# A change to a kernel

A Trainium2 kernel in raw Bass. Each change is traced through the code before it is run; then its result is given, and at the end why.

## The inputs

From the reference program:

~~~python
kernel_name = 'mk_prb_d4_jaxref_r8_775e81'
~~~

The reference program's inputs, by name, type and shape:

~~~text
L0_attn_inputs: float32 [16, 256, 128]
L0_attn_W_in: float32 [128, 512]
L0_attn_K_conv: float32 [4, 1, 256]
L0_attn_b_conv: float32 [256]
L0_attn_W_x: float32 [128, 96]
L0_attn_W_dt: float32 [64, 256]
L0_attn_b_dt: float32 [256]
L0_attn_A_log: float32 [256, 16]
L0_attn_D: float32 [256]
L0_attn_W_out: float32 [256, 128]
L0_attn_b_out: float32 [128]
L0_ffn_norm_weight: float32 [128]
L0_ffn_router_weight: float32 [16, 128]
L0_ffn_router_bias: float32 [16]
L0_ffn_fc1_weight: float32 [12, 512, 128]
L0_ffn_fc1_bias: float32 [12, 512]
L0_ffn_fc2_weight: float32 [12, 128, 512]
L0_ffn_fc2_bias: float32 [12, 128]
L0_ffn_constant_vectors: float32 [2, 128]
L1_attn_Wq: float32 [128, 128]
L1_attn_bq: float32 [128]
L1_attn_Wk: float32 [128, 128]
L1_attn_bk: float32 [128]
L1_attn_Wv: float32 [128, 128]
L1_attn_bv: float32 [128]
L1_attn_Wo: float32 [128, 128]
L1_attn_bo: float32 [128]
L1_ffn_w1: float32 [8, 352, 128]
L1_ffn_w2: float32 [8, 128, 352]
L1_ffn_w3: float32 [8, 352, 128]
L1_ffn_new_w1: float32 [1, 352, 128]
L1_ffn_new_w2: float32 [1, 128, 352]
L1_ffn_new_w3: float32 [1, 352, 128]
L1_ffn_gate_weight: float32 [8, 128]
L1_ffn_new_gate_weight: float32 [1, 128]
L1_ffn_gate_bias: float32 [1]
L2_attn_w_qkv: float32 [128, 384]
L2_attn_b_qkv: float32 [384]
L2_attn_a_q: float32 [8, 16]
L2_attn_b_q: float32 [16, 8]
L2_attn_a_v: float32 [8, 16]
L2_attn_b_v: float32 [16, 8]
L2_attn_w_proj: float32 [128, 128]
L2_attn_b_proj: float32 [128]
L2_ffn_ln_g: float32 [128]
L2_ffn_ln_b: float32 [128]
L2_ffn_attn_w: float32 [128, 128]
L2_ffn_attn_b: float32 [128]
L2_ffn_gate_w: float32 [128, 8]
L2_ffn_w1: float32 [8, 128, 512]
L2_ffn_b1: float32 [8, 512]
L2_ffn_w2: float32 [8, 512, 128]
L2_ffn_b2: float32 [8, 128]
L2_ffn_next_w: float32 [128, 128]
L2_ffn_next_b: float32 [128]
L3_attn_ln_g: float32 [128]
L3_attn_ln_b: float32 [128]
L3_attn_W_in: float32 [128, 640]
L3_attn_b_in: float32 [640]
L3_attn_W_out: float32 [256, 128]
L3_attn_b_out: float32 [128]
L3_attn_gamma_q: float32 [128]
L3_attn_beta_q: float32 [128]
L3_attn_gamma_k: float32 [128]
L3_attn_beta_k: float32 [128]
L3_ffn_wg: float32 [128, 8]
L3_ffn_w1: float32 [8, 128, 512]
L3_ffn_b1: float32 [8, 512]
L3_ffn_w2: float32 [8, 512, 128]
L3_ffn_b2: float32 [8, 128]
~~~

## The kernel

This version passes the check below. Parts that the changes do not touch are left out, as marked.

~~~python
from collections import namedtuple
from contextlib import ExitStack, contextmanager
import concourse.bass as bass
from concourse import mybir
F32 = mybir.dt.float32
BF16 = mybir.dt.bfloat16
I32 = mybir.dt.int32
ALU = mybir.AluOpType
ACT = mybir.ActivationFunctionType
AX_X = mybir.AxisListType.X
P = 128
D = 128
BATCH, T = 16, 256
N = BATCH * T
NT = N // P
QT = T // P
# ... lines 17 to 46 left out
def section(nc, title, *names):
    sems = [nc.alloc_semaphore(f"{title}_{n}") for n in names]
# ... lines 49 to 54 left out
def rows(ap):
    return ap.rearrange("p a b -> p (a b)")
# ... lines 57 to 76 left out
def normalise(nc, g, title, src, dst, dst_t, scale_col=None, bias_col=None, pool_job=None,
# ... lines 78 to 80 left out
    with section(nc, title, "cols_in", "stats_done", "aggr_done", "var_ready", "std_ready", "rstd_step", "xn_ready",
# ... lines 82 to 92 left out
        second_row = second is not None and second.row is not None
# ... lines 94 to 99 left out
        with nc.Block() as block:
            @block.sync
            def _(sp):
                nonlocal n_cols
                for c, col in enumerate((scale_col, bias_col)):
                    if col is not None:
                        sp.dma_start(cols[:, c:c + 1], col).then_inc(s.cols_in, 16)
                        n_cols += 16
                if router is not None:
                    sp.dma_start(W[:], router).then_inc(s.router_in, 16)
                if router_scale is not None:
# ... lines 111 to 115 left out
                if disp is not None:
# ... lines 117 to 125 left out
            def _(dve):
# ... lines 127 to 146 left out
                if router_scale is not None:
# ... lines 148 to 163 left out
            def _(pe):
# ... lines 165 to 170 left out
                if router_scale is not None:
                    pe.wait_ge(s.router_scaled, 1)
                elif router is not None:
                    pe.wait_ge(s.router_in, 16)
                for i in range(NT):
# ... lines 176 to 180 left out
                    if i % G == G - 1:
                        ins.then_inc(s.turned, 1)
                        if router is not None and b >= 2:
                            logits(b - 2)
                if router is not None:
# ... lines 186 to 189 left out
            def _(act):
# ... lines 191 to 199 left out
                for b in range(NT // G):
                    act.wait_ge(s.turned, b + 1)
                    to = dst_t[:, b * G * P:(b + 1) * G * P]
                    if scale_col is not None:
                        nc.scalar.activation(to, g.ps[:, b % LB, :], ACT.Identity, scale=cols[:, 0:1],
# ... lines 205 to 226 left out
def mamba_front(nc, g, t, u, gate_d, delta, bc3, r, disp, ybuf, scattered, f):
# ... lines 228 to 235 left out
    with section(nc, "front", *ROUTE, "xz_ready", "gate_ready", "gate_out0", "gate_out1", "act_done", "biased",
# ... lines 237 to 246 left out
        with ExitStack() as early:
            job = routing(nc, g, s, lambda name, shape, dt=F32: early.enter_context(
                nc.sbuf_tensor(f"route0_{name}", shape, dt)), t, "route0", E0, 2, CAP0, FIRST_MLP0, r, banks=(4, 5),
                scale=r.r2[:])
# ... lines 251 to 262 left out
        with nc.Block() as block:
# ... lines 264 to 287 left out
            def _(pe):
                def chunk(ch):
# ... lines 290 to 292 left out
                    elif ch == BESIDE + 1:
                        pe.wait_ge(s.act_done, BATCH)
# ... lines 295 to 310 left out
                for b in range(BATCH):
                    p, at = b % 2, b * T
# ... lines 313 to 318 left out
                    if b >= 2:
                        pe.wait_ge(s.act_done, b - 1)
                    for c in range(DC):
                        for i, (k, shift) in enumerate(SHIFTS):
                            lo, hi = max(0, -shift), T - max(0, shift)
                            nc.tensor.matmul(g.ps[:, 2 * p, c * T + lo:c * T + hi], f.wk[:, k, c * P:(c + 1) * P],
                                             g.xn_t[:, at + lo + shift:at + hi + shift], start=(i == 0),
                                             stop=(i == len(SHIFTS) - 1))
                    for c in range(DC):
                        ins = nc.tensor.matmul(g.ps[:, 2 * p + 1, c * T:(c + 1) * T],
                                               f.w[:, DI + c * P:DI + (c + 1) * P],
                                               g.xn_t[:, at:at + T], start=True, stop=True)
# ... lines 331 to 338 left out
            def _(act):
# ... lines 340 to 349 left out
                def exponent(ch):
                    act.wait_ge(s.abs_done, ch + 1)
                    nc.scalar.activation(e[:, :, cols(ch)], e[:, :, cols(ch)], ACT.Exp,
                                         scale=-1.0).then_inc(s.exp_done, 1)
                nc.scalar.preload_act_table(ACT.Silu)
                act.wait_ge(r.bias_in, 32)
                for b in range(BATCH):
# ... lines 357 to 366 left out
                    nc.scalar.activation(rows(gate[:, p]), g.ps[:, 2 * p + 1, :], ACT.Silu).then_inc(s.gate_ready, 1)
# ... lines 368 to 370 left out
                    ins.then_inc(s.act_done, 1)
# ... lines 372 to 430 left out
                give(BESIDE + 1)
                take(BESIDE + 2)
                give(BESIDE + 2)
                dve.wait_ge(s.neg_a, 1)
                nc.vector.tensor_scalar(f.a_neg[:], f.a_neg[:], -1.0, None, ALU.mult).then_inc(s.neg_a, 1)
                for ch in range(NCH):
                    dve.wait_ge(s.ln_done, ch + 1)
                    d = delta[:, :, cols(ch)]
                    nc.vector.scalar_tensor_tensor(out=d, in0=d, scalar=0.0, in1=e[:, :, cols(ch)],
                                                   op0=ALU.max, op1=ALU.add).then_inc(s.delta_done, 1)
def state_selection(nc, pool, sel, filled):
    nc.gpsimd.memset(sel[:], 0.0).then_inc(filled, 1)
    pool.wait_ge(filled, 1)
    for q in range(3):
        v = sel[2 * DS * q:2 * DS * (q + 1), :]
        nc.gpsimd.affine_select(out=v, in_=v, compare_op=ALU.not_equal, fill=1.0, base=0,
                                pattern=[[-1, 2 * DS]], channel_multiplier=1).then_inc(filled, 1)
        pool.wait_ge(filled, q + 2)
def mamba_scan(nc, g, t, u, gate_d, delta, bc3, sel, disp, ybuf, r, scattered, f):
    PAIRS = DS // 2
    NQ = BATCH * PAIRS
    NU = NQ * DC
    DA, C_BANK, E0_BANK, BO, Y_BANK, E1_BANK = 0, 3, 4, 5, 6, 7
    RING = 3
    NE, CT = E0 - FIRST_MLP0, CAP0 // P
    W2, B1, B2, WN = FC * P, 2 * FC * P, 2 * FC * P + FC, 2 * FC * P + FC + D
    FIRST, SPACING = 1, 6
    TURN, UP0, UP1, DOWN0, DOWN1 = 0, 2, 4, 6, 7
    A_TURN, A_UP0, A_UP1 = 2, 4, 6
    GRP, SLOTS = 4, 4
    NGRP = NT // GRP
    Q_GATHER = FIRST + SPACING * (NE - 1) + 11
    Q_LAST = NQ - 3
    names = [f"gathered{j}" for j in range(NGRP)]
# ... lines 465 to 471 stand in the diff
        du = s.sb("du", [P, 2, DC, T])
        hc = s.sb("hc", [P, RING, 2, T])
        yg = s.sb("yg", [P, DC, T])
        gate = s.sb("gate", [P, 2, DC, T])
        o_sb = s.sb("o_sb", [P, QT, D])
        ew = s.sb("ew", [P, 2, WN])
        exin = s.sb("exin", [P, 2, CT, D])
        ext = s.sb("ext", [P, CAP0])
        eht = s.sb("eht", [P, FC, CAP0])
        eyo = s.sb("eyo", [P, CT, D])
        free = g.xn_t[:].rearrange("p (k n t) -> p k n t", n=2, t=T)
# ... lines 483 to 488 stand in the diff
        def row(i):
            return sel[:, i:i + 1].to_broadcast([3 * 2 * DS, P])
        def phase(q, offset):
            e, rest = divmod(q - FIRST - offset, SPACING)
            return e if rest == 0 and 0 <= e < NE else None
        def due(q):
# ... lines 495 to 500 stand in the diff
                def load_gate(b):
                    if b >= 2:
                        sp.wait_ge(s.yg_ready, b - 1)
                    sp.dma_start(gate[:, b % 2], gate_d[:, :, b * T:(b + 1) * T]).then_inc(gate_in[b % 2], 16)
                def load_weights(e):
                    if e >= 2:
                        sp.wait_ge(s.y_ready, e - 1)
                    sp.dma_start(ew[:, e % 2], t["f0_packed"][e]).then_inc(ew_in[e % 2], 16)
                def load_tokens(e):
                    if e >= 2:
                        sp.wait_ge(s.turned, e - 1)
                    sp.dma_start(exin[:, e % 2], disp[e * CAP0:(e + 1) * CAP0, :].rearrange("(t p) d -> p t d", p=P)
                                 ).then_inc(ex_in[e % 2], 16)
                def store_result(e):
                    sp.wait_ge(s.y_out, e + 1)
                    sp.dma_start(ybuf[e * CAP0:(e + 1) * CAP0, :].rearrange("(t p) d -> p t d", p=P),
                                 eyo[:]).then_inc(s.stored, 16)
                load_gate(0)
                load_gate(1)
                load_weights(0)
                load_weights(1)
                sp.wait_ge(scattered, 2 * NT * 16)
                load_tokens(0)
                load_tokens(1)
                for q in range(NQ):
                    b, pr = divmod(q, PAIRS)
                    e = phase(q, TURN + 1)
                    if e is not None and e + 2 < NE:
                        load_tokens(e + 2)
                    e = phase(q, DOWN1 + 2)
                    if e is not None:
                        store_result(e)
                        if e + 2 < NE:
                            load_weights(e + 2)
                    if b >= 1 and pr == 2 and b + 1 < BATCH:
                        load_gate(b + 1)
            @block.gpsimd
            def _(pool):
                nc.gpsimd.memset(exp_centre[:], EXP_CENTRE).then_inc(s.zeroed, 1)
                def inputs(b):
                    to = slice(b * T, (b + 1) * T)
                    nc.gpsimd.tensor_tensor(du[:, b % 2], delta[:, :, to], u[:, :, to], ALU.mult).then_inc(s.du_ready, 1)
                def skip_term(b):
                    if b >= 1:
                        pool.wait_ge(s.skip_used, b)
                    for c in range(DC):
                        ins = nc.gpsimd.tensor_scalar(skip[:, c, :], u[:, c, b * T:(b + 1) * T], d_col[:, c:c + 1], None,
                                                      ALU.mult)
                    ins.then_inc(s.skip_made, 1)
                def fetch(n):
                    i, k = divmod(n, 2)
                    j = i // GRP
# ... lines 553 to 559 stand in the diff
                inputs(0)
                skip_term(0)
                for q in range(NQ):
                    b, pr = divmod(q, PAIRS)
                    if pr == 0:
                        pool.wait_ge(s.du_ready, b + 1)
                    pool.wait_ge(s.b_copied, q + 1)
                    for c in range(DC):
                        i = q * DC + c
                        if i >= RING:
                            pool.wait_ge(s.scan_done, i - RING + 1)
                        nc.gpsimd.tensor_tensor(bu[:, i % RING], b_sb[:, q % 2],
                                                du[:, b % 2, c:c + 1, :].to_broadcast([P, 2, T]),
                                                ALU.mult).then_inc(s.bu_made, 1)
                    if pr == 3 and b + 1 < BATCH:
                        inputs(b + 1)
                    if pr == 5 and b + 1 < BATCH:
                        skip_term(b + 1)
                    for n in range(due(q - 1), due(q)):
                        fetch(n)
            @block.tensor
            def _(pe):
                def spread_b(q):
                    if q >= NQ:
                        return
                    b, pr = divmod(q, PAIRS)
                    if q >= 1:
                        pe.wait_ge(s.b_copied, q)
                    if b >= 1 and pr == 4:
                        pe.wait_ge(s.o_taken, b)
                    for n in range(2):
                        ins = nc.tensor.matmul(bank(BO)[:, n, :], row(2 * pr + n), bc3[:, b * T:(b + 1) * T],
                                               start=True, stop=True)
                    ins.then_inc(s.b_ready, 1)
# ... lines 594 to 601 left out
                def skip_term(b):
# ... lines 603 to 605 left out
                    nc.tensor.matmul(g.ps[:, Y_BANK, :], g.ident[:], rows(skip[:]), start=True,
                                     stop=False).then_inc(s.skip_used, 1)
                def sum_states(i):
                    q, c = divmod(i, DC)
                    pe.wait_ge(s.hc_ready, i + 1)
                    for n in range(2):
                        ins = nc.tensor.matmul(bank(Y_BANK)[:, c, :], g.ident[:], hc[:, i % RING, n, :], start=False,
                                               stop=(i % (PAIRS * DC) == PAIRS * DC - 1 and n == 1))
                    ins.then_inc(s.sum_done, 1)
                def project(b, ahead):
                    pe.wait_ge(s.yg_ready, b + 1)
                    if ahead < NQ:
                        pe.wait_ge(s.b_copied, ahead)
                    for k in range(QT):
                        for c in range(DC):
                            ins = nc.tensor.matmul(g.ps[:, BO, k * D:(k + 1) * D], yg[:, c, k * P:(k + 1) * P],
                                                   w_out[:, c, :], start=(c == 0), stop=(c == DC - 1))
                    ins.then_inc(s.o_ready, 1)
                def expert(q, part):
                    for half, offset in ((0, DOWN0), (1, DOWN1)):
                        e = phase(q, offset)
                        if e is None:
                            continue
                        pe.wait_ge(s.act_done, (e + 1) * FC)
                        i = 2 * half + part
                        out = g.ps[:, E1_BANK, i * D:(i + 1) * D]
                        for f in range(FC):
                            nc.tensor.matmul(out, eht[:, f, i * P:(i + 1) * P],
                                             ew[:, e % 2, W2 + f * P:W2 + (f + 1) * P], start=(f == 0), stop=False)
                        ins = nc.tensor.matmul(out, g.ident[:, 0:1].to_broadcast([P, P]), ew[:, e % 2, B2:B2 + D],
                                               start=False, stop=True)
                        if i == CT - 1:
                            ins.then_inc(s.y_ready, 1)
                    for half, offset in ((0, UP0), (1, UP1)):
                        e = phase(q, offset)
                        if e is None:
                            continue
# ... lines 643 to 654 stand in the diff
                        pe.wait_ge(ex_in[e % 2], (e // 2 + 1) * 16)
                        if e >= 1:
                            pe.wait_ge(s.act_done, e * FC)
                        for i in range(CT):
                            ins = nc.tensor.transpose(g.ps[:, E0_BANK, i * P:(i + 1) * P], exin[:, e % 2, i, :],
                                                      g.ident[:])
                        ins.then_inc(s.turned, 1)
                spread_b(0)
                spread_b(1)
                for q in range(NQ):
                    b, pr = divmod(q, PAIRS)
                    spread_c(q)
                    if q >= 1:
                        sum_states(2 * q - 1)
                    if b >= 1 and pr == 3:
                        spread_b(q + 1)
                    elif not (b >= 1 and pr == 2):
                        spread_b(q + 2)
                    expert(q, 0)
                    if pr == 0:
                        skip_term(b)
                    sum_states(2 * q)
                    if b >= 1 and pr == 2:
                        project(b - 1, q + 2)
                    if b >= 1 and pr == 3:
                        spread_b(q + 2)
                    expert(q, 1)
                sum_states(NU - 1)
                project(BATCH - 1, NQ)
            @block.scalar
            def _(act):
                act.wait_ge(s.zeroed, 2)
                def decay(i):
                    q, c = divmod(i, DC)
                    b, pr = divmod(q, PAIRS)
                    if i >= RING:
                        act.wait_ge(s.scan_done, i - RING + 1)
                    for n in range(2):
                        state = 2 * pr + n
                        ins = nc.scalar.activation(bank(DA + i % RING)[:, n, 1:T], delta[:, c, b * T + 1:(b + 1) * T],
                                                   ACT.Exp, scale=a_neg[:, c, state:state + 1], bias=exp_centre[:])
                    ins.then_inc(s.da_ready, 1)
                def copy_b(q):
                    if q >= NQ:
                        return
                    act.wait_ge(s.b_ready, q + 1)
                    if q >= 2:
                        act.wait_ge(s.bu_made, (q - 1) * DC)
                    nc.scalar.copy(rows(b_sb[:, q % 2]), g.ps[:, BO, :]).then_inc(s.b_copied, 1)
                def take_out(b):
                    act.wait_ge(s.o_ready, b + 1)
                    if b >= 1:
                        act.wait_ge(s.x_done, b)
                    nc.scalar.copy(rows(o_sb[:]), g.ps[:, BO, 0:QT * D]).then_inc(s.o_taken, 1)
                def expert(q):
                    e = phase(q, A_TURN)
                    if e is not None:
                        act.wait_ge(s.turned, e + 1)
                        if e >= 1:
                            act.wait_ge(s.h_ready, e * FC)
                        nc.scalar.copy(ext[:], g.ps[:, E0_BANK, :]).then_inc(s.xt_ready, 1)
                    for half, offset in ((0, A_UP0), (1, A_UP1)):
# ... lines 717 to 739 stand in the diff
                v = nc.vector
                v.memset(g.ps[:, DA:DA + RING, :].rearrange("p k (n t) -> p (k n) t", t=T)[:, :, 0:1], 0.0
                         ).then_inc(s.zeroed, 1)
                def unit(i):
                    q, c = divmod(i, DC)
                    dve.wait_ge(s.da_ready, i + 1)
                    dve.wait_ge(s.bu_made, i + 1)
                    v.tensor_tensor_scan(rows(h[:, i % 2]), g.ps[:, DA + i % RING, :], rows(bu[:, i % RING]), 0.0,
                                         ALU.mult, ALU.add).then_inc(s.scan_done, 1)
                    dve.wait_ge(s.scan_done, i + 1)
                    dve.wait_ge(s.c_ready, q + 1)
                    if i >= RING:
                        dve.wait_ge(s.sum_done, i - RING + 1)
                    v.tensor_tensor(hc[:, i % RING], h[:, i % 2], bank(C_BANK), ALU.mult).then_inc(s.hc_ready, 1)
                def gated(b):
                    dve.wait_ge(s.sum_done, (b + 1) * PAIRS * DC)
                    dve.wait_ge(gate_in[b % 2], (b // 2 + 1) * 16)
                    if b >= 1:
                        dve.wait_ge(s.o_ready, b)
                    v.tensor_tensor(yg[:], bank(Y_BANK), gate[:, b % 2], ALU.mult).then_inc(s.yg_ready, 1)
                def add(b):
                    dve.wait_ge(s.o_taken, b + 1)
                    xs = g.x[:, b * QT:(b + 1) * QT, :]
                    v.tensor_tensor(xs, xs, o_sb[:], ALU.add).then_inc(s.x_done, 1)
                def take_result(e):
                    dve.wait_ge(s.y_ready, e + 1)
# ... lines 766 to 795 stand in the diff
        pace(i)
        for k in range(top):
            pool.indirect_dma_start(disp, bass.IndirectOffsetOnAxis(ap=r.scat_i[:, k, i:i + 1], axis=0),
                                    src[:, i, :], None, bounds_check=disp.shape[0] - 1,
                                    oob_is_err=False).then_inc(done, 16)
    pool.wait_ge(done, 16 * (tiles[-1] + 1) * top)
ROUTE = ("r_in", "r_iota", "r_step", "r_shift", "r_exp", "r_chosen", "r_pos", "r_placed", "r_done")
def routing(nc, g, s, sb, t, title, n_exp, top, cap, first, r, banks=(1, 2), scale=None):
    E, K = n_exp, top
    LB, (POS, TOT) = 7, banks
    biased = title in ("route0", "route1")
    bias = r.bias if title == "route0" else sb("bias", [P, E])
    rev = sb("rev", [P, E])
    lg = sb("lg", [P, NT, E])
    p = sb("p", [P, NT, E])
    tmp = sb("tmp", [P, NT, E])
    oh = sb("onehot", [P, K, NT, E])
    chosen = sb("chosen", [P, NT, E], BF16)
    mx = sb("mx", [P, NT])
    val = sb("val", [P, K, NT])
    rm = sb("rm", [P, K, NT])
    sm = sb("sm", [P, NT])
    tot = sb("tot", [P, E, NT])
    inc = sb("inc", [P, E, NT])
    cont = sb("cont", [P, E, NT])
    pos = sb("pos", [P, NT, E])
    slot = sb("slot", [P, K, NT])
    keep = sb("keep", [P, K, NT])
    scat = sb("scat", [P, K, NT])
    cnt = sb("cnt", [P, E])
    cnt_i = sb("cnt_i", [P, E], I32)
    n_tiles = sb("n_tiles", [P, E])
    ends = sb("ends", [P, E])
    ones_e = sb("ones_e", [P, E])
    jot = sb("jot", [1, TILES1])
# ... lines 831 to 846 left out
    def scalar(act):
        act.wait_ge(s.r_shift, 1)
        if title == "route0":
            nc.scalar.activation(val[:, 0, :], sm[:], ACT.Tanh, scale=0.5)
            nc.scalar.activation(val[:, 1, :], sm[:], ACT.Tanh, scale=-0.5).then_inc(s.r_exp, 1)
# ... lines 852 to 858 left out
    def vector_choice(dve):
# ... lines 860 to 872 left out
        if scale is not None:
            c.step(v.tensor_tensor(lg[:], lps, per_token(scale), ALU.mult))
# ... lines 875 to 907 left out
    def vector_place(dve):
# ... lines 909 to 912 left out
        c.step(v.tensor_tensor_scan(rows(inc[:]), rows(cont[:]), rows(tot[:]), 0.0, ALU.mult, ALU.add))
# ... lines 914 to 916 left out
        if cap is None:
# ... lines 918 to 931 left out
        if cap is None:
# ... lines 933 to 1017 left out
def grouped(nc, g, s, sb, disp, ybuf, r, w13, w2):
# ... lines 1019 to 1026 left out
    x_in, stored = (s.x_in0, s.x_in1), (s.stored0, s.stored1)
# ... lines 1028 to 1033 left out
    def tensor(pe):
# ... lines 1035 to 1039 left out
        def transpose(j):
# ... lines 1041 to 1043 left out
            if j >= 4:
                pe.wait_ge(s.y_out, j - 3)
            nc.tensor.transpose(g.ps[:, 4 * (j % 2), 0:P], xin[:, j % 2, :], g.ident[:]).then_inc(s.turned, 1)
        def up(j):
# ... lines 1048 to 1053 left out
            for m in range(2):
                ins = nc.tensor.matmul(g.ps[:, 4 * p + 1 + m, 0:H1], xt[:, p, :],
                                       rows(w13[:, bass.ds(expert[j], 1), m * H1:(m + 1) * H1]), start=True, stop=True)
# ... lines 1057 to 1065 left out
        def down(j):
# ... lines 1067 to 1070 left out
            if j >= 2:
                pe.wait_ge(s.y_out, j - 1)
            for c, (lo, n) in enumerate(H1_CUTS):
                ins = nc.tensor.matmul(g.ps[:, 4 * p, P:2 * P], ht[0:n, p, c, :],
                                       rows(w2[0:n, bass.ds(expert[j], 1), c * D:(c + 1) * D]),
                                       start=(c == 0), stop=(c == NH - 1))
            ins.then_inc(s.y_ready, 1)
# ... lines 1078 to 1089 left out
        pe.wait_ge(s.y_out, NJ)
    def scalar(act):
# ... lines 1092 to 1100 left out
        for j in range(NJ):
            silu(j + 1)
            act.wait_ge(s.ht_turned, j + 1)
            if j >= 2:
                act.wait_ge(s.y_ready, j - 1)
# ... lines 1106 to 1108 left out
    def vector(dve):
# ... lines 1110 to 1122 left out
        def give(j):
# ... lines 1124 to 1126 left out
            dve.wait_ge(s.y_ready, j + 1)
            if j >= 2:
                dve.wait_ge(stored[p], j // 2 * 16)
            nc.vector.tensor_copy(yo[:, p, :], g.ps[:, 4 * p, P:2 * P]).then_inc(s.y_out, 1)
# ... lines 1131 to 1139 left out
    def gpsimd(pool):
        for j in range(NJ):
            pool.wait_ge(s.y_out, j + 1)
            pool.dma_start(ybuf[j * P:(j + 1) * P, :], yo[:, j % 2, :]).then_inc(stored[j % 2], 16)
        for p in range(2):
            pool.wait_ge(stored[p], len(range(p, NJ, 2)) * 16)
# ... lines 1146 to 1182 left out
def layer3(nc, g, t, out):
    with ExitStack() as c:
# ... lines 1185 to 1190 left out
        r.r2 = c.enter_context(nc.sbuf_tensor("factor3", [P, NT], F32))
        r.row = None
        gated_and_experts(nc, g, t, out, disp, ybuf, r)
def gated_and_experts(nc, g, t, out, disp, ybuf, r):
# ... lines 1195 to 1198 left out
    CT, WIDE = CAP3 // P, 3 * P
    W2, B1, B2, WN = FC * P, 2 * FC * P, 2 * FC * P + FC, 2 * FC * P + FC + D
    FIRST = 26
    GRP = 4
    NGRP = NT // GRP
    Q_GATHER = FIRST + NC + 1
    S_BANK, U_BANK, Z_BANK, V_BANK, O_BANK, TY_BANK, H_BANK = 0, 1, 2, 3, 4, 5, 6
    names = [f"gathered{j}" for j in range(NGRP)]
    with section(nc, "gau", *ROUTE, *names, "w_in", "xs_ready", "turned", "xt_ready",
                 "z_ready", "u_ready", "v_ready", "z_done", "u_done", "v_done", "vb_done", "scaled", "qk_ready",
                 "s_ready", "relu_done", "a_ready", "o_ready", "g_ready", "f_ready", "f_taken", "x_step", "scattered",
                 "ex_in0", "ex_in1", "ew_in0", "ew_in1", "e_turned", "ext_ready", "h_ready", "act_done", "y_ready",
                 "y_out", "stored0", "stored1", "combined", "out_done") as s:
# ... lines 1212 to 1220 left out
        ew = s.sb("ew", [P, 2, WN])
        ex_in, ew_in, stored = (s.ex_in0, s.ex_in1), (s.ew_in0, s.ew_in1), (s.stored0, s.stored1)
        def weights(sp):
# ... lines 1224 to 1227 left out
            for e in range(2):
                sp.dma_start(ew[:, e], t["f3_packed"][e]).then_inc(ew_in[e], 16)
# ... lines 1230 to 1232 left out
        xs = s.sb("xs", [P, 4, QT, D])
# ... lines 1234 to 1241 left out
        at = s.sb("at", [P, QT, T])
        gt = s.sb("gt", [P, EC, T])
        exin = s.sb("exin", [P, 2, CT, D])
        ext = s.sb("ext", [P, 2, WIDE])
        eht = s.sb("eht", [P, 2, FC, WIDE])
        eyo = s.sb("eyo", [P, 2, CUTS[0][1], D])
        gb = s.sb("gb", [P, NT, D])
        gathered = s.sems[len(ROUTE):len(ROUTE) + NGRP]
# ... lines 1250 to 1253 left out
        def combine_step(j):
            return max(Q_GATHER + 3 * (j + 1) + 6, 4 * (GRP * (j + 1) // QT) + 1)
        def combined_at(step):
            return [j for j in range(NGRP) if combine_step(j) == step]
        with nc.Block() as block:
            @block.sync
            def _(sp):
                def load_weights(e):
                    sp.wait_ge(s.y_out, 2 * e - 2)
                    sp.dma_start(ew[:, e % 2], t["f3_packed"][e]).then_inc(ew_in[e % 2], 16)
# ... lines 1264 to 1268 left out
                def store_result(c):
                    n = CUTS[c % 2][1]
                    sp.wait_ge(s.y_out, c + 1)
                    sp.dma_start(ybuf[chunk_rows(c), :].rearrange("(t p) d -> p t d", p=P),
                                 eyo[:, c % 2, 0:n]).then_inc(stored[c % 2], 16)
# ... lines 1274 to 1282 left out
                for j in range(NGRP):
                    sp.wait_ge(s.combined, (j + 1) * GRP)
                    sp.wait_ge(s.f_taken, (j + 1) * GRP // QT)
                    tiles = slice(j * GRP, (j + 1) * GRP)
                    sp.dma_start(out.rearrange("(t p) d -> p t d", p=P)[:, tiles, :],
                                 g.x[:, tiles, :]).then_inc(s.out_done, 16)
                sp.wait_ge(s.out_done, NGRP * 16)
            @block.gpsimd
            def _(pool):
# ... lines 1292 to 1297 left out
                for p in range(2):
                    pool.wait_ge(stored[p], NC // 2 * 16)
                for i in range(NT):
                    pool.indirect_dma_start(gb[:, i, :], None, ybuf,
                                            bass.IndirectOffsetOnAxis(ap=r.rows_i[:, 0, i:i + 1], axis=0),
                                            bounds_check=ybuf.shape[0] - 1,
                                            oob_is_err=False).then_inc(gathered[i // GRP], 16)
            @block.tensor
            def _(pe):
                pe.wait_ge(s.w_in, 144)
                def turn(b):
# ... lines 1309 to 1315 left out
                    for i in range(QT):
                        ins = nc.tensor.transpose(g.ps[:, Z_BANK, i * P:(i + 1) * P], xs[:, b % 4, i, :], g.ident[:])
# ... lines 1318 to 1349 left out
                def values(b):
# ... lines 1351 to 1354 left out
                    for c in range(EC):
                        for kt in range(QT):
                            ins = nc.tensor.matmul(g.ps[:, O_BANK, c * T:(c + 1) * T],
                                                   v[:, b % 2, kt, c * P:(c + 1) * P], at[:, kt, :],
# ... lines 1359 to 1367 left out
                def turn_tokens(c):
# ... lines 1369 to 1375 left out
                    if c >= 3:
                        pe.wait_ge(s.y_out, c - 2)
# ... lines 1378 to 1381 left out
                def up(c, half):
# ... lines 1383 to 1388 left out
                    for f in (2 * half, 2 * half + 1):
                        if 4 * c + f >= 2:
                            pe.wait_ge(s.act_done, 4 * c + f - 1)
                        nc.tensor.matmul(g.ps[:, H_BANK + f % 2, 0:n * P], ew[:, e % 2, f * P:(f + 1) * P],
                                         ext[:, c % 2, 0:n * P], start=True, stop=True).then_inc(s.h_ready, 1)
                def down(c):
# ... lines 1395 to 1397 left out
                    pe.wait_ge(s.act_done, 4 * c + 4)
                    if c >= 1:
                        pe.wait_ge(s.y_out, c)
                    pe.wait_ge(s.ext_ready, min(c + 3, NC))
                    for i in range(n):
                        for f in range(FC):
                            ins = nc.tensor.matmul(g.ps[:, TY_BANK, i * D:(i + 1) * D], eht[:, c % 2, f, i * P:(i + 1) * P],
                                                   ew[:, e % 2, W2 + f * P:W2 + (f + 1) * P], start=(f == 0),
                                                   stop=(f == FC - 1))
                    ins.then_inc(s.y_ready, 1)
# ... lines 1408 to 1432 left out
            def _(act):
                def scaled_rows(b):
# ... lines 1435 to 1438 left out
                    for i in range(QT):
                        tile = b * QT + i
                        ins = nc.scalar.activation(xs[:, b % 4, i, :], g.xn[:, tile, :], ACT.Copy,
                                                   scale=r2[:, tile:tile + 1])
                    ins.then_inc(s.xs_ready, 1)
                def take_turned(b):
# ... lines 1445 to 1449 left out
                    nc.scalar.activation(xt[:, b % 4], g.ps[:, Z_BANK, 0:T], ACT.Identity, scale=ln_g[:],
# ... lines 1451 to 1465 left out
                def silu_v(b):
# ... lines 1467 to 1471 left out
                    nc.scalar.activation(rows(v[:, b % 2]), rows(vb[:, b % 2]), ACT.Silu).then_inc(s.v_done, 1)
                def hidden(c, half):
# ... lines 1474 to 1476 left out
                    if half == 0 and c >= 2:
                        act.wait_ge(s.y_ready, c - 1)
                    for f in (2 * half, 2 * half + 1):
                        act.wait_ge(s.h_ready, 4 * c + f + 1)
                        nc.scalar.activation(eht[:, c % 2, f, 0:n * P], g.ps[:, H_BANK + f % 2, 0:n * P], ACT.Relu,
                                             bias=ew[:, e % 2, B1 + f:B1 + f + 1]).then_inc(s.act_done, 1)
# ... lines 1483 to 1508 left out
            def _(dve):
# ... lines 1510 to 1513 left out
                def attend(b):
                    dve.wait_ge(s.s_ready, b + 1)
                    vv.tensor_scalar(rows(rl[:]), g.ps[:, S_BANK, :], 0.0, None, ALU.max).then_inc(s.relu_done, 1)
# ... lines 1517 to 1519 left out
                    vv.tensor_tensor(at[:], rl[:], rl[:], ALU.mult).then_inc(s.a_ready, 1)
# ... lines 1521 to 1542 left out
                def gated(b):
# ... lines 1544 to 1547 left out
                    vv.tensor_tensor(rows(gt[:]), g.ps[:, O_BANK, :], rows(ut[:, b % 2]), ALU.mult).then_inc(s.g_ready, 1)
# ... lines 1549 to 1554 left out
                def take_tokens(c):
# ... lines 1556 to 1561 left out
                    vv.tensor_copy(ext[:, c % 2, 0:n * P], g.ps[:, TY_BANK, 0:n * P]).then_inc(s.ext_ready, 1)
                def take_result(c):
                    if not 0 <= c < NC:
                        return
                    n, e = CUTS[c % 2][1], c // 2
                    dve.wait_ge(s.y_ready, c + 1)
                    if c >= 2:
                        dve.wait_ge(stored[c % 2], c // 2 * 16)
                    vv.tensor_tensor(eyo[:, c % 2, 0:n], g.ps[:, TY_BANK, 0:n * D].rearrange("p (t d) -> p t d", d=D),
                                     ew[:, e % 2, None, B2:B2 + D].to_broadcast([P, n, D]),
                                     ALU.add).then_inc(s.y_out, 1)
                def combine(j):
                    dve.wait_ge(gathered[j], GRP * 16)
                    dve.wait_ge(s.f_taken, (j + 1) * GRP // QT)
                    for i in range(j * GRP, (j + 1) * GRP):
                        vv.scalar_tensor_tensor(out=g.x[:, i, :], in0=gb[:, i, :], scalar=r.w[:, 0, i:i + 1],
                                                in1=g.x[:, i, :], op0=ALU.mult, op1=ALU.add).then_inc(s.combined, 1)
# ... lines 1579 to 1582 left out
                for step in range(STEPS):
# ... lines 1584 to 1596 left out
                    take_result(c - 1)
                    for n in combined_at(step):
                        combine(n)
                for n in range(NGRP):
                    if combine_step(n) >= STEPS:
                        combine(n)
PROJECT = ("p_w_in", "p_mm", "p_yq", "p_yk", "p_high", "p_rem", "p_mid", "p_low", "p_stored0", "p_stored1", "p_stored2",
           "p_stored3")
def projections(nc, g, s, sb, w, b, q_parts, k_parts, early_load):
# ... lines 1606 to 1611 left out
    stored = (s.p_stored0, s.p_stored1, s.p_stored2, s.p_stored3)
    def sync(sp):
        for ch in range(NCH):
            sp.wait_ge(s.p_low, ch + 1)
            for m, out in ((0, q_parts), (1, k_parts)):
                sp.dma_start(out[:, :, ch * CH:(ch + 1) * CH].rearrange("a r t -> r a t"),
                             parts[:, ch % PB, 3 * m:3 * m + 3]).then_inc(stored[ch % PB], 16)
            if ch == EARLY:
                sp.wait_ge(stored[0], 32)
            if EARLY <= ch < EARLY + 4:
                early_load(sp, (ch - EARLY) // 2, (ch - EARLY) % 2)
        for p in range(PB):
            sp.wait_ge(stored[p], len(range(p, NCH, PB)) * 32)
# ... lines 1625 to 1663 left out
    def scalar(act):
# ... lines 1665 to 1671 left out
        def high(ch):
            act.wait_ge(s.p_yq, ch + 1)
            act.wait_ge(s.p_yk, ch + 1)
            if ch >= PB:
                act.wait_ge(stored[ch % PB], ch // PB * 32)
# ... lines 1677 to 1690 left out
def attention(nc, g, title, prologue, project, wv, bv, wo, bo, q_parts, k_parts, causal, scale, moe=None, disp=None,
              ybuf=None, r=None, dense=None):
    PAIRS = HEADS // 2
# ... lines 1694 to 1697 left out
    BUFS = 4
    KR, KM = 48, 50
    HR = P // 2
# ... lines 1701 to 1707 left out
    GRP = 4
    NGRP = NT // GRP
    NCH = N // 512
    names = [f"gathered{j}" for j in range(NGRP)]
    if moe:
        names += ["x_in0", "x_in1", "turned", "xt_ready", "ab_ready", "a_ready", "h_ready", "ht_turned", "ht_ready",
                  "y_ready", "y_out", "stored0", "stored1", "combined"]
# ... lines 1715 to 1717 left out
    with section(nc, title, *names, *PROJECT, "w_in", "filled", "ones_set", "consts", "biased", "qk_in0", "qk_in1", "qk_in2", "qk_in3",
# ... lines 1719 to 1735 left out
        gathered = s.sems[:NGRP]
# ... lines 1737 to 1744 left out
        def load_half(sp, b, half):
            tok, p, at = slice(b * T, (b + 1) * T), b % BUFS, half * HR
            for row, n in ((0, 3), (3, 2), (5, 1)):
                sp.dma_start(qs[at + row * HD:at + (row + n) * HD, p], q_parts[
                    0:n, :, tok].rearrange("a (d g j) t -> g (a d) j t", g=2, j=PAIRS)[half]).then_inc(qk_in[p], 16)
                sp.dma_start(ks[at + row * HD:at + (row + n) * HD, p], k_parts[
# ... lines 1751 to 1754 left out
        def fill(pool):
# ... lines 1756 to 1761 left out
            if causal:
# ... lines 1763 to 1766 left out
                for at in (0, HR):
                    for h in range(2):
                        e, k, q = (c[at:at + HR, h, :] for c in (half_eye, ahead_k, ahead_q))
# ... lines 1770 to 1792 left out
        if moe:
            gb = s.sb("gb", [P, NT, D])
            gathered_rows = (g.xn, gb)
# ... lines 1796 to 1800 left out
        def due_sums(step):
            if not moe:
                return []
            n = step - (fetch_step(2 * GRP - 1) + 5)
            j, i = divmod(n, 12)
            if 0 <= j < NGRP and i < 2 * GRP:
                return [j * 2 * GRP + i]
# ... lines 1808 to 1815 left out
        with nc.Block() as block:
# ... lines 1817 to 1842 left out
            def _(pool):
# ... lines 1844 to 1849 left out
                if moe:
                    scatter(nc, pool, r.scattered, g.xn, disp, r, 2)
                    job.gpsimd(pool)
                    for n in range(2 * NT):
                        i, k = divmod(n, 2)
                        pool.wait_ge(s.s_ready, fetch_step(n))
                        pool.indirect_dma_start(gathered_rows[k][:, i, :], None, ybuf,
                                                bass.IndirectOffsetOnAxis(ap=r.rows_i[:, k, i:i + 1], axis=0),
                                                bounds_check=ybuf.shape[0] - 1,
                                                oob_is_err=False).then_inc(gathered[i // GRP], 16)
            @block.tensor
            def _(pe):
# ... lines 1862 to 1958 left out
                def project_values(b):
                    pe.wait_ge(s.mt_ready, b + 1)
                    for k in range(QT):
                        at = b * T + k * P
                        ins = nc.tensor.matmul(g.ps[:, MISC, k * D:(k + 1) * D], g.xn_t[:, at:at + P], wv_s[:],
# ... lines 1964 to 1997 left out
            def _(act):
# ... lines 1999 to 2002 left out
                def exponent(i):
# ... lines 2004 to 2006 left out
                    at = 2 * s_slot(i)
                    nc.scalar.activation(pr[:, i % RING], g.ps[:, at:at + 2, 0:W], ACT.Exp,
                                         scale=scale).then_inc(s.p_ready, 1)
# ... lines 2010 to 2030 left out
            def _(dve):
# ... lines 2032 to 2039 left out
                def reduce(i):
                    b, j = divmod(i, PAIRS)
                    dve.wait_ge(s.m_ready, i + 1)
                    at = 2 * m_slot(i)
                    if causal:
                        v.tensor_reduce(mb[:, b % 2, j, :].rearrange("p (g n) -> p g n", g=2),
                                        g.ps[:, at:at + 2, 0:W].rearrange("p g (n k) -> p g n k", k=P),
                                        AX_X, ALU.max).then_inc(s.m_taken, 1)
                    else:
                        v.tensor_reduce(mb[:, b % 2, j, :],
                                        g.ps[:, at:at + 2, :].rearrange("p g (n k) -> p (g n) k", k=T),
# ... lines 2051 to 2073 left out
                def sum_rows(n):
                    i, k = divmod(n, 2)
                    dve.wait_ge(gathered[i // GRP], 2 * GRP * 16)
                    if n >= 1:
                        dve.wait_ge(s.combined, n)
                    v.scalar_tensor_tensor(out=g.x[:, i, :], in0=gathered_rows[k][:, i, :], scalar=r.w[:, k, i:i + 1],
                                           in1=g.x[:, i, :], op0=ALU.mult, op1=ALU.add).then_inc(s.combined, 1)
                sums = 0
                for step in steps:
# ... lines 2083 to 2100 left out
                    if b >= 1 and j == OUT:
# ... lines 2102 to 2104 left out
                        if sums:
                            dve.wait_ge(s.combined, sums)
                        if dense and step >= MID:
                            dve.wait_ge(s.f_added, E2)
                        xs = g.x[:, (b - 1) * QT:b * QT, :]
                        v.tensor_tensor(xs, xs, g.ps[:, MISC, 0:QT * D].rearrange("p (k d) -> p k d", k=QT),
# ... lines 2111 to 2178 left out
def dense_experts(nc, g, s, sb, t):
    MB, RUN = 2, N // 2 // E2
    C = MB * RUN
    CT = C // P
    W2, B1, B2, WN = FC * P, 2 * FC * P, 2 * FC * P + FC, 2 * FC * P + FC + 1
    H_BANK, A_BANK, Y_BANK, T_BANK, Z_BANK = 0, 4, 5, 6, 7
# ... lines 2185 to 2196 left out
    xs = sb("xs", [P, E2, CT, D])
# ... lines 2198 to 2226 left out
    def gpsimd(pool):
        pool.wait_ge(s.f_r2, 8)
        for e in range(E2):
            for i, tile in enumerate(tiles(e)):
                ins = nc.gpsimd.tensor_scalar(xs[:, e, i, :], g.xn[:, tile, :], r2[:, tile:tile + 1], None, ALU.mult)
            ins.then_inc(s.f_xs, 1)
    def tensor(pe):
        pe.wait_ge(s.fc_in, 96)
        def turn(e):
# ... lines 2236 to 2240 left out
            for i in range(CT):
                ins = nc.tensor.transpose(g.ps[:, T_BANK, i * P:(i + 1) * P], xs[:, e, i, :], g.ident[:])
# ... lines 2243 to 2290 left out
    def scalar(act):
        nc.scalar.preload_act_table(ACT.Gelu)
        act.wait_ge(s.fc_in, 96)
        def take_turned(e):
# ... lines 2295 to 2299 left out
            nc.scalar.activation(x2[:, e % 2], g.ps[:, T_BANK, :], ACT.Identity, scale=ln_g[:],
# ... lines 2301 to 2367 left out
def layer0(nc, g, t, x_in):
    with ExitStack() as l:
# ... lines 2370 to 2382 left out
        r.r2 = l.enter_context(nc.sbuf_tensor("factor0", [P, NT], F32))
# ... lines 2384 to 2416 left out
        g.ps = ctx.enter_context(nc.psum_tensor("banks", [P, 8, 512], F32))
        g.x = sb("x_tok", [P, NT, D])
# ... lines 2419 to 2423 left out
        g.before = sb("before", [P, P], BF16)
# ... lines 2425 to 2526 left out
~~~

## The check

Each version is built for the chip and then run in the instruction-level simulator with its race detector on. The run must end, and the outputs must be finite and agree with the reference within bounds. A version can fail by a data race, a semaphore race, a deadlock, NaN or inf, wrong values, a read of memory that it has not written, or a refusal by the build. The simulator fills memory that was never written with NaN and refuses most reads of bytes that still belong to an earlier tile.

## Change 1, to the kernel above

~~~diff
--- before.py
+++ after.py
@@ -465,7 +465,7 @@
     with section(nc, "scan", *names, "skip_made", "skip_used", "zeroed", "du_ready", "b_ready", "b_copied", "bu_made",
                  "da_ready", "scan_done", "c_ready", "hc_ready", "sum_done", "yg_ready", "o_ready", "o_taken", "x_done",
                  "gate_in0", "gate_in1", "ew_in0", "ew_in1", "ex_in0", "ex_in1", "turned", "xt_ready", "h_ready",
-                 "act_done", "y_ready", "y_out", "stored", "combined") as s:
+                 "act_done", "y_ready", "y_out", "stored", "weighted0", "weighted1", "combined") as s:
         a_neg, d_col, w_out = f.a_neg, f.d_col, f.w_out
         skip = s.sb("skip", [P, DC, T])
         exp_centre = s.sb("exp_centre", [P, 1])
@@ -483,6 +483,7 @@
         bu, b_sb, h = free[:, 0:3], free[:, 3:5], free[:, 5:7]
         gb = g.xn[:].rearrange("p (j k i) d -> p j k i d", j=SLOTS, k=2)
         gathered = s.sems[:NGRP]
+        weighted, weighted_bank = (s.weighted0, s.weighted1), (E0_BANK, E1_BANK)
         gate_in, ew_in, ex_in = (s.gate_in0, s.gate_in1), (s.ew_in0, s.ew_in1), (s.ex_in0, s.ex_in1)
         def bank(i):
             return g.ps[:, i, :].rearrange("p (n t) -> p n t", t=T)
@@ -495,6 +496,9 @@
             if q < Q_GATHER:
                 return 0
             return min(2 * NT, -(-(q - Q_GATHER + 1) * 2 * NT // (Q_LAST - 4 - Q_GATHER)))
+        def combined_at(q):
+            return range(due(q - 3) // (2 * GRP), due(q - 2) // (2 * GRP)) if 0 <= q < NQ else range(0)
+        last_groups = range(due(NQ - 3) // (2 * GRP), NGRP)
         with nc.Block() as block:
             @block.sync
             def _(sp):
@@ -553,7 +557,8 @@
                     if n == 0:
                         pool.wait_ge(s.stored, NE * 16)
                     if n % (2 * GRP) == 0 and j >= SLOTS:
-                        pool.wait_ge(s.combined, (j - SLOTS + 1) * 2 * GRP)
+                        for choice in range(2):
+                            pool.wait_ge(weighted[choice], j - SLOTS + 1)
                     pool.indirect_dma_start(gb[:, j % SLOTS, k, i % GRP, :], None, ybuf,
                                             bass.IndirectOffsetOnAxis(ap=r.rows_i[:, k, i:i + 1], axis=0),
                                             bounds_check=ybuf.shape[0] - 1, oob_is_err=False).then_inc(gathered[j], 16)
@@ -643,12 +648,12 @@
                         if half == 0 and part == 0:
                             pe.wait_ge(ew_in[e % 2], (e // 2 + 1) * 16)
                             pe.wait_ge(s.xt_ready, e + 1)
-                            if e >= 1:
-                                pe.wait_ge(s.y_out, e)
+                        if half == 0 and part == 1 and e >= 1:
+                            pe.wait_ge(s.y_out, e)
                         if half == 1:
                             pe.wait_ge(s.act_done, e * FC + part + 1)
                         f = 2 * half + part
-                        nc.tensor.matmul(g.ps[:, (E1_BANK, E0_BANK)[part], :], ew[:, e % 2, f * P:(f + 1) * P], ext[:],
+                        nc.tensor.matmul(g.ps[:, (E0_BANK, E1_BANK)[part], :], ew[:, e % 2, f * P:(f + 1) * P], ext[:],
                                          start=True, stop=True).then_inc(s.h_ready, 1)
                     e = phase(q, TURN)
                     if e is not None and part == 1:
@@ -717,23 +722,43 @@
                         e = phase(q, offset)
                         if e is None:
                             continue
-                        for f, at in ((2 * half, E1_BANK), (2 * half + 1, E0_BANK)):
+                        for f, at in ((2 * half, E0_BANK), (2 * half + 1, E1_BANK)):
                             act.wait_ge(s.h_ready, e * FC + f + 1)
                             if e >= 1 and f == 0:
                                 act.wait_ge(s.y_ready, e)
                             nc.scalar.activation(eht[:, f, :], g.ps[:, at, :], ACT.Gelu,
                                                  bias=ew[:, e % 2, B1 + f:B1 + f + 1]).then_inc(s.act_done, 1)
+                def weigh(j, k):
+                    act.wait_ge(gathered[j], 2 * GRP * 16)
+                    if j == 0:
+                        act.wait_ge(s.y_out, NE)
+                    else:
+                        act.wait_ge(s.combined, 2 * (j - 1) + k + 1)
+                    for i in range(GRP):
+                        ins = nc.scalar.activation(g.ps[:, weighted_bank[k], i * D:(i + 1) * D],
+                                                   gb[:, j % SLOTS, k, i, :], ACT.Copy,
+                                                   scale=r.w[:, k, j * GRP + i:j * GRP + i + 1])
+                    ins.then_inc(weighted[k], 1)
                 copy_b(0)
                 for q in range(NQ):
                     b, pr = divmod(q, PAIRS)
                     decay(2 * q)
                     if not (b >= 1 and pr == 3):
                         copy_b(q + 1)
+                    for j in combined_at(q - 1):
+                        weigh(j, 1)
                     decay(2 * q + 1)
                     if b >= 1 and pr == 3:
                         take_out(b - 1)
                         copy_b(q + 1)
                     expert(q)
+                    for j in combined_at(q):
+                        weigh(j, 0)
+                for j in combined_at(NQ - 1):
+                    weigh(j, 1)
+                for j in last_groups:
+                    for k in range(2):
+                        weigh(j, k)
                 take_out(BATCH - 1)
             @block.vector
             def _(dve):
@@ -766,30 +791,40 @@
                     if e >= 1:
                         dve.wait_ge(s.stored, e * 16)
                     v.tensor_copy(rows(eyo[:]), g.ps[:, E1_BANK, :]).then_inc(s.y_out, 1)
-                def combine(j):
-                    dve.wait_ge(gathered[j], 2 * GRP * 16)
-                    for k in range(2):
-                        for i in range(j * GRP, (j + 1) * GRP):
-                            v.scalar_tensor_tensor(out=g.x[:, i, :], in0=gb[:, j % SLOTS, k, i % GRP, :],
-                                                   scalar=r.w[:, k, i:i + 1], in1=g.x[:, i, :],
-                                                   op0=ALU.mult, op1=ALU.add).then_inc(s.combined, 1)
-                        dve.wait_ge(s.combined, (j * 2 + k + 1) * GRP)
+                added = 0
+                def combine(j, k):
+                    dve.wait_ge(weighted[k], j + 1)
+                    n = 2 * j + k
+                    if n:
+                        dve.wait_ge(s.combined, n)
+                    if added:
+                        dve.wait_ge(s.x_done, added)
+                    xs = rows(g.x[:, j * GRP:(j + 1) * GRP, :])
+                    v.tensor_tensor(xs, g.ps[:, weighted_bank[k], :], xs, ALU.add).then_inc(s.combined, 1)
                 for q in range(NQ):
                     b, pr = divmod(q, PAIRS)
                     unit(2 * q)
                     if b >= 1 and pr == 0:
                         gated(b - 1)
+                    e = phase(q, DOWN1 + 1)
+                    if e is not None:
+                        take_result(e)
+                    for j in combined_at(q - 1):
+                        combine(j, 0)
                     unit(2 * q + 1)
                     if b >= 1 and pr == 5:
                         add(b - 1)
-                    e = phase(q, DOWN1)
-                    if e is not None:
-                        take_result(e)
-                    for j in range(due(q - 3) // (2 * GRP), due(q - 2) // (2 * GRP)):
-                        combine(j)
-                for j in range(due(NQ - 3) // (2 * GRP), NGRP):
-                    combine(j)
+                        added = b
+                    for j in combined_at(q - 1):
+                        combine(j, 1)
+                for j in combined_at(NQ - 1):
+                    for k in range(2):
+                        combine(j, k)
+                for j in last_groups:
+                    for k in range(2):
+                        combine(j, k)
                 gated(BATCH - 1)
+                dve.wait_ge(s.combined, 2 * NGRP)
                 add(BATCH - 1)
 def scatter(nc, pool, done, src, disp, r, top, tiles=range(NT), pace=lambda i: None):
     for i in tiles:
~~~

### Trace

1. Hunks in order.
   - Semaphore list: adds `weighted0` and `weighted1`, after the `gathered` names.
   - Names: `weighted`, and `weighted_bank` = (E0_BANK 4, E1_BANK 7).
   - Helpers: `combined_at(q)` and `last_groups`.
   - Pool `fetch`: the slot-free wait moves from `combined` to both `weighted` semaphores; slots of `gb`.
   - PE up-projection: part 0 now writes bank 4 and part 1 bank 7; the `y_out` wait moves to part 1.
   - ACT: bank order swapped in `expert`; new `weigh(j, k)` writes bank 4 or 7 from `gb`, scaled by `r.w`; calls placed in the q loop.
   - DVE: `take_result` moves from DOWN1 after the second unit to DOWN1 + 1 after the first; `combine(j, k)` becomes one 512-wide add from PSUM into `g.x`; `combined` now counts 1 per call; new waits on `x_done` and `combined`.

2. Constants. `bank` is 512 wide as (n=2, t=256), and the Y bank holds DC by T, so DC = 2. NT = 32, GRP = 4, NGRP = 8. `sel` has 3·2·DS partitions, at most 128, and `pr == 5` occurs; DS = 16 fits, giving PAIRS = 8, NQ = 128, Q_LAST = 125. NE is in the omitted lines; FIRST + 6·(NE−1) + 11 must stay below 121. `gathered = s.sems[:NGRP]` still names the first eight semaphores, since the additions come later.

3. PE up-projection into bank 4, f = 0. Does the matmul overwrite transposed tokens before ACT copies them? Part 0 waits `s.xt_ready, e + 1`, which the copy of E0 into `ext` raises. Closed. f = 1 into bank 7: the previous expert's result sits there until DVE copies it. `if half == 0 and part == 1 and e >= 1: pe.wait_ge(s.y_out, e)` closes that. f = 2 into bank 4 waits `act_done` e·FC + 1, the Gelu of f = 0; f = 3 into bank 7 waits e·FC + 2, the Gelu of f = 1. ACT reads f = 0 and 2 from E0, f = 1 and 3 from E1, matching. The down matmuls into bank 7 wait (e+1)·FC, and the next transpose into bank 4 waits `act_done` e·FC for its own e. All orders hold.

4. Does the later `take_result` deadlock with PE? For expert e it now runs at offset 8, between the two units. Offset 8 is UP0 of e+1, where PE waits for `y_out` in `expert(q, 1)`. Before that PE has issued `spread_c(q)`, `sum_states(2q-1)` and `sum_states(2q)`. DVE's `unit(2q)` needs `da_ready`, `bu_made`, `c_ready` q+1 and `sum_done` 2q−2, all earlier. At pr = 0, `gated(b-1)` needs `sum_done` 16b, given by `sum_states(2q-1)`. `take_result` needs `y_ready` e+1 from offset 7 and `stored` e·16 from SP's store of e−1, three steps after its DOWN1 + 1 slot at the latest. SP stores at offset 9, after `y_out`. No cycle.

5. Schedule of groups. `due` reaches 64 at q = 120, so `combined_at` yields its last group by q = 122; `last_groups` = range(64//8, 8) is empty, as is `combined_at(127)`. Could two groups fall in one q? Then DVE would issue `combine(j+1, 0)`, waiting for `combined` 2j+2, before `combine(j, 1)`, a deadlock. That needs over 8 gathers per step, so a denominator 121 − Q_GATHER of 7 or less, i.e. NE of 18 or more. The omitted NE decides; for NE = 16 the denominator is 19 and the rate is about 3.4. For NE = 17 it is 13, about 5. A single group per step is the likely case.

6. Example NE = 16: Q_GATHER = 102. due(102) = 4, due(103) = 7, due(104) = 11. Group 0 is in `combined_at(106)`, as due(103)//8 = 0 and due(104)//8 = 1. ACT runs `weigh(0, 0)` at the end of q = 106 and `weigh(0, 1)` in q = 107 before `decay(215)`. DVE adds choice 0 after `unit(214)` and choice 1 after `unit(215)`. ACT's `weigh(0, 1)` waits only for gathers and `y_out`, so DVE's `da_ready` wait in `unit(215)` is met. A later `weigh(j, k)` waits `combined` 2(j−1)+k+1, exactly the value after `combine(j-1, k)`, whose issue lies at least one q earlier. No cycle.

7. Bank handover. For j = 0, `act.wait_ge(s.y_out, NE)` means DVE has read the last result from bank 7, and the last up and down matmuls have finished; bank 4 was last read by ACT itself. For j ≥ 1 the `combined` wait frees the same bank. DVE reads only after `weighted[k]` j+1, raised by the last of four activations. The Trainium skill on PSUM says ScalarE's queue is strict FIFO, and the same last-instruction increment serves `decay`. ACT on one bank while DVE reads the other is two different banks, so no collision.

8. Slot reuse in `gb`. Only ACT reads `gb` now. Fetch of group 4 into slot 0 waits `weighted[0] >= 1` and `weighted[1] >= 1`, both reads of group 0. Deadlock? At 3.4 per step group 4 starts near q = 111 (due(110) = 31, due(111) = 34), while group 0 is weighed by q = 107. Group 7 starts at due > 56: due(118) = 58, q = 118; group 3 ends at due(111) = 34, so it is weighed at 113 and 114. Pool has made its `bu` for q before fetching, so ACT can advance. Closed.

9. `g.x` updates. Does `combine` race with `add` on the same tiles? `combine` waits `x_done, added`, and `added = b` is set after `add(b - 1)`, so the closure reads the right count. Two combines are ordered by `combined, n`. In the other direction `add(b-1)` no longer has a trailing wait on the combines. At pr = 5 with `combine(j, 0)` just issued, `unit(2q+1)` intervenes and waits on its own `scan_done`.

10. The harder case is `combine(7, 1)` near q = 123 (tiles 28 to 31) before `add(14)` at q = 125 (tiles 28, 29). Several units lie between, each with a wait on a later DVE instruction's completion. The Trainium skill on VectorE says one intervening DVE op, or a semaphore, removes the stale read. Here both lie in between, so the pair closes. The final `add(15)` has `dve.wait_ge(s.combined, 2 * NGRP)`, count 16.

11. Operands. `weigh` writes fp32 PSUM from SBUF with a [P, 1] scale; `scaled_rows` uses the same form of Copy, legal on ScalarE. Four outputs of 128 columns fill 512. `combine` has one PSUM input and one SBUF input, in place with identical patterns, 512 elements each side. `r.w` was already read here by the removed code. Values: w·gb rounded, then added, choice 0 before 1; only rounding differs.

12. Weighing up. The riskiest access is the add on `g.x` after `combine` without its own wait, closed by the intervening units' `scan_done` waits. The remaining doubt is the omitted NE and the two-groups-per-step deadlock. The forecast is a pass.

Verdict before the run: it passes the check (chance of passing: 84 in 100).

### Result

The version passed the check. It also gave the right result on a Trainium2 chip.

## Why change 1 passed

A near version failed with a data race:

~~~text
RaceCondition: Single-core race (core 0)
READ(x_tok) without proper synchronization with prior op WRITE(x_tok) which is DVE instruction #765, but this READ is only synchronized with DVE instructions through #763.
Prior Instruction I-7818 : DVE TensorTensor wait:S[scan_o_taken]>=14 out=[dt.float32@x_tok_set+3328:[[4096, 128], [1, 256]]] in=[dt.float32@x_tok_set+3328:[[4096, 128], [1, 256]], dt.float32@scan_o_sb_set:[[256, 128], [1, 256]]] op=AluOpType.add  update:S[scan_x_done]++1
[cut]
~~~

From that version to this one:

~~~diff
--- before.py
+++ after.py
@@ -792,4 +792,5 @@
                         dve.wait_ge(s.stored, e * 16)
                     v.tensor_copy(rows(eyo[:]), g.ps[:, E1_BANK, :]).then_inc(s.y_out, 1)
+                added = 0
                 def combine(j, k):
                     dve.wait_ge(weighted[k], j + 1)
@@ -797,4 +798,6 @@
                     if n:
                         dve.wait_ge(s.combined, n)
+                    if added:
+                        dve.wait_ge(s.x_done, added)
                     xs = rows(g.x[:, j * GRP:(j + 1) * GRP, :])
                     v.tensor_tensor(xs, g.ps[:, weighted_bank[k], :], xs, ALU.add).then_inc(s.combined, 1)
@@ -812,4 +815,5 @@
                     if b >= 1 and pr == 5:
                         add(b - 1)
+                        added = b
                     for j in combined_at(q - 1):
                         combine(j, 1)
@@ -821,4 +825,5 @@
                         combine(j, k)
                 gated(BATCH - 1)
+                dve.wait_ge(s.combined, 2 * NGRP)
                 add(BATCH - 1)
 def scatter(nc, pool, done, src, disp, r, top, tiles=range(NT), pace=lambda i: None):
~~~

The weakest place is `combine` reading `g.x` tiles that `add` has just written on the same engine. `add` ends in `.then_inc(s.x_done, 1)`. `combine` now issues `dve.wait_ge(s.x_done, added)`, and `added = b` stands directly after `add(b - 1)`, so the count covers every add issued so far.

The near version lacks those lines. Its message names an add with `scan_o_taken` >= 14, hence `add(13)`. Offset 3328 is 26·128, so it covers tiles 26 and 27, inside group 6. The reader's id is cut; it is likely `combine(6, 1)`, placed right after `add(b - 1)`. The add is #765 and the reader is synchronized only through #763, likely the scan whose `scan_done` the unit waits on.

The deciding rule comes from the message and the VectorE page: order on the engine's queue does not make a read after write safe; a wait does.

The opposite order, `combine` then `add` on the same tiles, is held by the unit between them: its scan is issued after `combine`, and `dve.wait_ge(s.scan_done, i + 1)` waits for that scan.

In the kernel before the change, `combine` also followed `add` without a wait on `x_done`, but ran one step earlier for each group; likely a later unit's wait then lay between conflicting pairs.

The trace in hindsight. Step 9 decided it: "`combine` waits `x_done, added`" is exactly the wait whose absence the near run reports. Steps 10 and 12 put the riskiest pair as `combine` before `add`; the near run shows the other direction breaking, which step 9 had closed.

Steps 5, 6 and 8 took NE = 16 as an example because NE is left out; their `due` values recompute correctly. The near run does not fit that example, though: with NE = 16 and step 2's PAIRS = 8, group 6 would be combined at q = 121, with several units after `add(13)` at q = 117, so the step numbers in 6 and 8 are likely not this kernel's. Step 2's DS = 16 is also a guess. Step 4's "three steps after its DOWN1 + 1 slot at the latest" is unsupported for the store, though SP waits only on earlier results, so no cycle follows.

The pass settles the doubt about two groups in one step deadlocking.

To carry over. When accumulation into a shared tensor is moved to a different point among other VectorE read-modify-writes of it, check each neighbouring pair in both directions for a wait on the earlier instruction, or on a later one of that engine, before the second access.
